# A change to a kernel

A Trainium2 kernel in raw Bass. Each change is traced through the code before it is run; then its result is given, and at the end why.

## The inputs

From the reference program:

~~~python
kernel_name = 'mk_vit_tower_d1_tok_img768_r4_91eeea'
~~~

The reference program's inputs, by name, type and shape:

~~~text
x: float32 [4, 4, 224, 224]
L0_tok_W: float32 [192, 4, 4, 4]
L0_tok_b: float32 [192]
L0_attn_Wq: float32 [192, 192]
L0_attn_bq: float32 [192]
L0_attn_Wk: float32 [192, 192]
L0_attn_bk: float32 [192]
L0_attn_Wv: float32 [192, 192]
L0_attn_bv: float32 [192]
L0_attn_alphas: float32 [12, 6]
L0_ffn_w1: float32 [768, 192]
L0_ffn_b1: float32 [768]
L0_ffn_alpha_w1: float32 [768]
L0_ffn_alpha_a1: float32 [192]
L0_ffn_w2: float32 [192, 768]
L0_ffn_b2: float32 [192]
L0_ffn_alpha_w2: float32 [192]
L0_ffn_alpha_a2: float32 [768]
~~~

## The kernel

This version passes the check below. Parts that the changes do not touch are left out, as marked.

~~~python
import math
import numpy as np
import concourse.bass as bass
from concourse import mybir
from contextlib import ExitStack
FP32 = mybir.dt.float32
BF16 = mybir.dt.bfloat16
ALU = mybir.AluOpType
ACT = mybir.ActivationFunctionType
AX = mybir.AxisListType
BATCH, CHANNELS, SIDE, PATCH = 4, 4, 224, 4
GRID = SIDE // PATCH
TOKENS = GRID * GRID
PATCH_LEN = CHANNELS * PATCH * PATCH
HIDDEN, HEADS, ORDER = 192, 12, 5
HEAD_DIM = HIDDEN // HEADS
FFN = 768
EPS = 1e-5
TILE = 448
TILES = TOKENS // TILE
UNITS = BATCH * TILES
SUB = 112
SUBS = TILE // SUB
ALL = BATCH * TOKENS
CHUNK = 128
# ... lines 26 to 29 left out
GROUPS = HEADS // GROUP
VW = HEAD_DIM + 1
# ... lines 32 to 43 left out
MAGIC = 1.5 * 2.0 ** 23
QN, QP = -8.0, 7.0
def at_least(eng, sem, value):
    if not isinstance(value, int) or value > 0:
        eng.wait_ge(sem, value)
def hold(eng, passed, sem, value):
    eng.wait_ge(sem, value)
    eng.sem_inc(passed, 1)
def token_phase(nc, pat, wt, pe, wqk, wv, bias_r, alphas, key_rows, h_d, qk_d, v_d, g_d, kb_d):
    K1 = HIDDEN - 128
    with ExitStack() as ctx:
        def sb(name, shape, dt):
            return ctx.enter_context(nc.sbuf_tensor(name, shape, dt))
        def sem(name):
            return ctx.enter_context(nc.semaphore(name))
# ... lines 59 to 63 left out
        ident = sb("ident_f", [128, 128], FP32)
# ... lines 65 to 67 left out
        mv = sb("mv", [SUB, 2, SUBS, 2], FP32)
# ... lines 69 to 81 left out
        tok_ps = ctx.enter_context(nc.psum_tensor("tok_ps", [128, 2, 512], FP32))
        xt_ps = ctx.enter_context(nc.psum_tensor("xt_ps", [128, 2, 512], FP32))
# ... lines 84 to 86 left out
        consts_in = sem("t_consts_in")
# ... lines 88 to 94 left out
        tile_in = [sem(f"t_tile_in{p}") for p in range(2)]
        tok_ready, h_done, st_done, mv_done, ve_done, sd_done, rs_done, xn_done = (
# ... lines 97 to 102 left out
        passed = sem("passed_waits")
        block = ctx.enter_context(nc.Block())
        def units(eng, first, body):
            first()
            for u in (0, 1):
                body(u, u, True)
            with eng.Fori(1, UNITS // 2 - 1) as t:
                for p in (0, 1):
                    body(2 * t + p, p, True)
            body(UNITS - 2, 0, True)
            body(UNITS - 1, 1, False)
# ... lines 114 to 116 left out
        pe_rows, h_rows, v_rows = rows(pe), rows(h_d), rows(v_d)
        @block.sync
        def _(sp):
            def load(u, p):
                if not isinstance(u, int) or u >= 2:
                    sp.wait_ge(tok_ready, u - 1)
                    sp.wait_ge(h_done, u - 1)
                    sp.sem_inc(passed, 1)
                sp.dma_start(pat_sb[0:PATCH_LEN, p, :], pat["x"][:, bass.ds(u * TILE, TILE)]).then_inc(tile_in[p], 16)
                sp.dma_start(pe_sb[:, p, :, :], pe_rows[bass.ds(u, 1), :, :, :].rearrange("u p s d -> p (u s) d")).then_inc(tile_in[p], 16)
# ... lines 127 to 148 left out
            def body(u, p, more):
                if not isinstance(u, int) or u < UNITS - 2:
                    load(u + 2, p)
                store(u, p)
# ... lines 153 to 163 left out
        def _(pe_):
            def front(u, p):
                pe_.wait_ge(tile_in[p], half(u, p) * 32 + 32)
                at_least(pe_, h_done, u)
                for s in range(SUBS):
                    mm = nc.tensor.matmul(tok_ps[0:SUB, s // 2, (s % 2) * HIDDEN:(s % 2 + 1) * HIDDEN],
                                          pat_sb[:, p, s * SUB:(s + 1) * SUB], wt_sb[:], start=True, stop=True)
                mm.then_inc(tok_ready, 1)
# ... lines 172 to 183 left out
            def turn(u, p):
                pe_.wait_ge(xn_done, SUBS * u + SUBS)
                at_least(pe_, xt_copied, 2 * u)
                for s in range(SUBS):
                    nc.tensor.transpose(xt_ps[:, 0, s * SUB:(s + 1) * SUB], xn[:, p, s, 0:128], ident[0:SUB, 0:SUB])
                    mm = nc.tensor.transpose(xt_ps[0:K1, 1, s * SUB:(s + 1) * SUB], xn[:, p, s, 128:HIDDEN], ident[0:SUB, 0:SUB])
# ... lines 190 to 213 left out
        def _(dve):
# ... lines 215 to 220 left out
            scale = 1.0 / math.sqrt(HEAD_DIM)
# ... lines 222 to 231 left out
            def front(u, p):
# ... lines 233 to 248 left out
            def normal(u, p):
                dve.wait_ge(sd_done, u + 1)
                nc.vector.reciprocal(rs[:, p, :], sd[:, p, :]).then_inc(rs_done, 1)
                dve.wait_ge(rs_done, u + 1)
                if not isinstance(u, int) or u >= 2:
                    dve.wait_ge(xt_ready, u - 1)
                for s in range(SUBS):
                    nc.vector.tensor_scalar(xn[:, p, s, :], h_sb[:, p, s, :], mv[:, p, s, 0:1], rs[:, p, s:s + 1],
                                            ALU.subtract, ALU.mult).then_inc(xn_done, 1)
            def body(u, p, more):
                if more:
                    front(u + 1, 1 - p)
                for m in range(QK_TILES):
                    i = p * QK_TILES + m
                    dve.wait_ge(hi_done, QK_TILES * u + (m + 1))
                    if not isinstance(u, int) or u >= 2:
                        dve.wait_ge(lo_done, QK_TILES * (u - 2) + (m + 1))
                    nc.vector.tensor_tensor(rest[:, i, :], qk_ps[:, i % 2, 0:TILE], parts[:, p, m, HI, :],
                                            ALU.subtract).then_inc(rest_done, 1)
                    if more and m == 0:
                        normal(u + 1, 1 - p)
# ... lines 270 to 273 left out
        def _(act):
            def front(u, p):
                act.wait_ge(ve_done, u + 1)
                if not isinstance(u, int) or u >= 2:
                    act.wait_ge(rs_done, u - 1)
                nc.scalar.activation(sd[:, p, :], ve[:, p, :], ACT.Sqrt).then_inc(sd_done, 1)
# ... lines 280 to 286 left out
            def turned(u, p):
                act.wait_ge(xt_ready, u + 1)
                if not isinstance(u, int) or u >= 2:
                    act.wait_ge(v_ready, u - 1)
                nc.scalar.copy(xt[:, p, 0, :], xt_ps[:, 0, 0:TILE]).then_inc(xt_copied, 1)
                nc.scalar.copy(xt[0:K1, p, 1, :], xt_ps[0:K1, 1, 0:TILE]).then_inc(xt_copied, 1)
# ... lines 293 to 320 left out
        def _(pool):
            for t in range(TILES):
                pool.wait_ge(g_mid, t + 1)
                nc.gpsimd.tensor_tensor(g_parts[:, LO, t * TILE:(t + 1) * TILE], g_rest[:, t % 2, :],
                                        g_parts[:, MID, t * TILE:(t + 1) * TILE], ALU.subtract).then_inc(g_done, 1)
            def body(u, p, more):
                for m in range(QK_TILES):
                    i = p * QK_TILES + m
                    pool.wait_ge(mid_done, QK_TILES * u + (m + 1))
                    nc.gpsimd.tensor_tensor(parts[:, p, m, LO, :], rest[:, i, :], parts[:, p, m, MID, :],
                                            ALU.subtract).then_inc(lo_done, 1)
            units(pool, lambda: None, body)
def attention_phase(nc, ident_d, qk_d, v_d, g_d, kb_d, ctx_d):
# ... lines 334 to 336 left out
    with ExitStack() as ctx:
        def sb(name, shape, dt):
            return ctx.enter_context(nc.sbuf_tensor(name, shape, dt))
        def sem(name):
            return ctx.enter_context(nc.semaphore(name))
        A = [sb(f"A{g}", [128, GROUP, PADDED], BF16) for g in range(GROUPS)]
        B = [sb(f"B{g}", [128, GROUP, PADDED], BF16) for g in range(GROUPS)]
        V = [sb(f"V{g}", [128, CHUNKS, GROUP, VW], FP32) for g in range(GROUPS)]
        P = sb("P", [128, 2, PAIRS, 2, TILE], FP32)
# ... lines 346 to 352 left out
        ident = sb("ident_b", [128, 128], BF16)
        st_ps = ctx.enter_context(nc.psum_tensor("st_ps", [128, PAIRS, 2, 512], FP32))
        s_ps = ctx.enter_context(nc.psum_tensor("s_ps", [128, SB, 512], FP32))
        o_ps = ctx.enter_context(nc.psum_tensor("o_ps", [128, 512], FP32))
        turn_ps = s_ps[0:GROUP * CHUNKS, 0, 0:CHUNK].bitcast(BF16)
        ident_in = sem("a_ident_in")
        ident_cast = sem("a_ident_cast")
# ... lines 360 to 365 left out
        turned, rows_done, shift_in = (sem("a_" + n) for n in ("turned", "rows_done", "shift_in"))
        st_full, p_done, pv_done, o_copied, ctx_out = (sem("a_" + n) for n in ("st_full", "p_done", "pv_done", "o_copied", "ctx_out"))
        passed = sem("a_passed_waits")
        block = ctx.enter_context(nc.Block())
# ... lines 370 to 379 left out
        def _(sp):
            sp.dma_start(ident_f[:], ident_d).then_inc(ident_in, 16)
            sp.sem_inc(ctx_out, 16)
            def load(b, g):
# ... lines 384 to 392 left out
                sp.dma_start(V[g][:, 0:CHUNKS - 1, :, :].rearrange("p c h w -> p c (h w)"),
                             v_d[bass.ds(b * TOKENS, full), cols].rearrange("(c p) w -> p c w", p=CHUNK)).then_inc(v_in[g], 16)
                sp.dma_start(V[g][0:LAST, CHUNKS - 1, :, :].rearrange("p h w -> p (h w)"),
                             v_d[bass.ds(b * TOKENS + full, LAST), cols]).then_inc(v_in[g], 16)
            def bias(g):
# ... lines 398 to 415 left out
            def store(b, n, it):
                hold(sp, passed, o_copied, n * TILES + it + 2)
                sp.dma_start(ctx_d[g_of[0], :, bass.ds(b * TOKENS + it * TILE, TILE)], ctx_sb[:]).then_inc(ctx_out, 16)
            g_of = [0]
            def body(b, g, n, left):
                g_of[0] = g
                if left == 2:
                    sp.wait_ge(pv_done, n * (TILES * CHUNKS) + 1)
                    sp.sem_inc(passed, 1)
                    load(after(b, g), (g + 2) % GROUPS)
                with sp.Fori(0, TILES - 1) as it:
                    store(b, n, it)
                if left:
                    shift_load(n + 1, (g + 1) % GROUPS)
                store(b, n, TILES - 1)
# ... lines 431 to 433 left out
        def _(pe):
            def score_max(g, base, it, i):
# ... lines 436 to 440 left out
                nc.tensor.matmul(s_ps[:, i % SB, 0:TILE], A[g][0:MAX_ROWS, h, k * CHUNK:(k + 1) * CHUNK],
                                 B[g][0:MAX_ROWS, h, bass.ds(it * TILE, TILE)], start=True, stop=True).then_inc(s_full, 1)
            def scores(g, base, it, k, pair):
# ... lines 444 to 446 left out
                for e in range(2):
                    h = 2 * pair + e
                    mm = nc.tensor.matmul(st_ps[:, pair, e, 0:TILE], B[g][:, h, k * CHUNK:(k + 1) * CHUNK],
                                          A[g][:, h, bass.ds(it * TILE, TILE)], start=True, stop=True)
                mm.then_inc(st_full, 1)
            def values(g, n_it, k):
# ... lines 453 to 455 left out
                for h in range(GROUP):
                    mm = nc.tensor.matmul(o_ps[32 * h:32 * h + VW, 0:TILE], V[g][:, k, h, :], P[:, k % 2, h // 2, h % 2, :],
                                          start=(k == 0), stop=(k == CHUNKS - 1))
                mm.then_inc(pv_done, 1)
            def turn(n):
                pe.wait_ge(lo_done, n + 1)
                for s in range(2):
                    mm = nc.tensor.transpose(turn_ps[:, s * CHUNK:(s + 1) * CHUNK], shift[:, s, :], ident[:])
                mm.then_inc(turned, 1)
            def first():
                pe.sem_inc(pv_done, 1)
                pe.wait_ge(ident_cast, 1)
# ... lines 468 to 503 left out
            def body(b, g, n, left):
# ... lines 505 to 507 left out
                hold(pe, passed, v_in[g], b * 32 + 32)
# ... lines 509 to 516 left out
            groups(pe, first, body)
        @block.scalar
        def _(act):
            act.wait_ge(ident_in, 16)
            nc.scalar.copy(ident[:], ident_f[:]).then_inc(ident_cast, 1)
            act.sem_inc(o_copied, 1)
            def body(b, g, n, left):
                with act.Fori(0, TILES) as it:
# ... lines 525 to 536 left out
                    nc.scalar.copy(ctx_sb[:], o_ps[:, 0:TILE]).then_inc(o_copied, 1)
            groups(act, lambda: None, body)
        @block.vector
        def _(dve):
            nc.vector.memset(o_ps[:], 0.0).then_inc(cleared, 1)
            dve.sem_inc(s_read, 1)
            dve.sem_inc(max_done, 1)
# ... lines 544 to 547 left out
            def tiles(m, fresh):
                dve.wait_ge(max_done, m + 1)
                for i in range(PER):
                    k, h = divmod(i, GROUP)
                    dve.wait_ge(s_full, m * PER + (i + 1))
                    nc.vector.reduce_max(tile_max[:, h, k:k + 1], s_ps[:, i % SB, 0:TILE], axis=AX.X).then_inc(s_read, 1)
# ... lines 554 to 558 left out
            def shifts(n):
                dve.wait_ge(max_done, n * TILES + (TILES + 1))
                nc.vector.tensor_scalar(neg[:], row_max[:], -1.0, None, ALU.mult).then_inc(neg_done, 1)
# ... lines 562 to 565 left out
                nc.vector.tensor_tensor(shift[:, 1, :], flat, shift[:, 0, :], ALU.subtract).then_inc(lo_done, 1)
                dve.wait_ge(turned, n + 1)
                at_least(dve, shift_in, n * 32)
                nc.vector.tensor_copy(shift_rows[:].rearrange("r s t -> r (s t)"), turn_ps[:, :]).then_inc(rows_done, 1)
            def first():
                tiles(0, True)
                with dve.Fori(1, TILES) as it:
                    tiles(it, False)
                shifts(0)
                tiles(TILES, True)
            def body(b, g, n, left):
                if left:
                    with dve.Fori(0, TILES - 1) as it:
                        tiles(n * TILES + it + (TILES + 1), False)
                    shifts(n + 1)
                if left == 2:
                    tiles(n * TILES + 2 * TILES, True)
            groups(dve, first, body)
def ffn_phase(nc, io, ident_d, ctx_d, h_d, out):
    KC = HIDDEN // 2
    MT = FFN // 128
    HALF = MT // 2
    FB = 3
    with ExitStack() as ctx:
        def sb(name, shape, dt):
            return ctx.enter_context(nc.sbuf_tensor(name, shape, dt))
        def sem(name):
            return ctx.enter_context(nc.semaphore(name))
        ident = sb("ident_f3", [128, 128], FP32)
        ident_b = sb("ident_b3", [128, 128], BF16)
        w1 = sb("w1", [128, MT, HIDDEN], FP32)
        w1q = sb("w1q", [128, MT, HIDDEN], BF16)
        w1t = sb("w1t", [KC, 2, FFN], BF16)
        w2 = sb("w2", [KC, 2, FFN], FP32)
        w2q = sb("w2q", [KC, 2, FFN], BF16)
        w2t = sb("w2t", [128, MT, HIDDEN], BF16)
        aw1 = sb("aw1", [128, MT], FP32)
        aw2 = sb("aw2", [KC, 2], FP32)
        inv1 = sb("inv1", [128, MT], FP32)
        inv2 = sb("inv2", [KC, 2], FP32)
        b1 = sb("b1", [128, MT], FP32)
        s1 = sb("s1", [128, MT], FP32)
        aa1 = sb("aa1", [128, HIDDEN], FP32)
# ... lines 609 to 614 stand in the diff
        cx = sb("cx", [128, 2, GROUPS, TILE], FP32)
        h = sb("h3", [SUB, 2, SUBS, HIDDEN], FP32)
        rec = sb("rec", [SUB, 2, SUBS, HEADS], FP32)
        att = sb("att", [SUB, 2, SUBS, HIDDEN], FP32)
# ... lines 619 to 626 stand in the diff
        y = sb("y", [SUB, SUBS, HIDDEN], FP32)
        yq = sb("yq", [SUB, SUBS, HIDDEN], FP32)
        yc = sb("yc", [SUB, SUBS, HIDDEN], BF16)
        xq = sb("xq", [SUB, SUBS, HIDDEN], BF16)
        xqt = sb("xqt", [KC, 2, TILE], BF16)
# ... lines 632 to 657 stand in the diff
            body(UNITS - 2, 0)
            body(UNITS - 1, 1)
        def from_unit(u, n):
            return not isinstance(u, int) or u >= n
        def before_last(u, n=1):
            return not isinstance(u, int) or u < UNITS - n
        h_rows = h_d.rearrange("(u s p) d -> u p s d", s=SUBS, p=SUB)
        out_rows = out.rearrange("b (u s p) d -> (b u) p s d", s=SUBS, p=SUB)
# ... lines 666 to 703 stand in the diff
                        for g in range(GROUPS):
# ... lines 705 to 741 stand in the diff
                    nc.vector.reciprocal(rec[:, p, :, :], c[:, :, 0:HEADS, HEAD_DIM]).then_inc(S["rec_done"], 1)
                    dve.wait_ge(S["rec_done"], u + 1)
                    if from_unit(u, 2):
                        dve.wait_ge(S["h2_done"], u - 1)
                    nc.vector.tensor_tensor(att[:, p, :, :].rearrange("q s (h w) -> q s h w", w=HEAD_DIM), c[:, :, 0:HEADS, 0:HEAD_DIM],
                                            rec[:, p, :, :].unsqueeze(3).to_broadcast([SUB, SUBS, HEADS, HEAD_DIM]),
                                            ALU.mult).then_inc(S["att_done"], 1)
                def statistics(u, p):
# ... lines 750 to 787 stand in the diff
                                            h[:, p, :, :].rearrange("q s d -> q (s d)"), att[:, p, :, :].rearrange("q s d -> q (s d)"),
                                            ALU.add).then_inc(S["h2_done"], 1)
                units(pool, nothing, body)
        xqt_ps = ctx.enter_context(nc.psum_tensor("xqt_ps", [KC, 2 * TILE], BF16))
        f_ps = ctx.enter_context(nc.psum_tensor("f_ps", [128, FB, 512], FP32))
        y_ps = ctx.enter_context(nc.psum_tensor("y_ps", [128, 2, 2, 512], FP32))
        block = ctx.enter_context(nc.Block())
        @block.sync
        def _(sp):
            def store(u, p):
                hold(sp, passed, S["o_done"], u + 1)
                sp.dma_start(out_rows[bass.ds(u, 1), :, :, :].rearrange("u p s d -> p (u s) d"), o[:, p, :, :]).then_inc(out_done[p], 16)
            units(sp, nothing, store)
            for p in range(2):
                sp.wait_ge(out_done[p], 16 * UNITS // 2)
        @block.tensor
        def _(pe):
            def front(u, p):
                pe.wait_ge(S["xq_done"], u + 1)
                at_least(pe, S["xqt_copied"], u)
                for c in range(2):
                    for s in range(SUBS):
                        mm = nc.tensor.transpose(xqt_ps[:, c * TILE + s * SUB:c * TILE + (s + 1) * SUB],
                                                 xq[:, s, c * KC:(c + 1) * KC], ident_b[0:SUB, 0:SUB])
                mm.then_inc(S["xqt_ready"], 1)
                pe.wait_ge(S["xqt_copied"], u + 1)
                for m in range(MT):
                    at_least(pe, S["gelu_done"], MT * u + (m - FB + 1))
                    for c in range(2):
                        mm = nc.tensor.matmul(f_ps[:, m % FB, 0:TILE], w1t[:, c, m * 128:(m + 1) * 128], xqt[:, c, :],
                                              start=(c == 0), stop=(c == 1))
                    mm.then_inc(S["f_ready"], 1)
            def body(u, p):
                if before_last(u):
                    front(u + 1, 1 - p)
                pe.wait_ge(S["hq_done"], u + 1)
                if from_unit(u, 2):
                    pe.wait_ge(S["sc_done"], u - 1)
                for s in range(SUBS):
                    for m in range(MT):
                        mm = nc.tensor.matmul(y_ps[0:SUB, p, s // 2, (s % 2) * HIDDEN:(s % 2 + 1) * HIDDEN],
                                              hq[:, m, s * SUB:(s + 1) * SUB], w2t[:, m, :], start=(m == 0), stop=(m == MT - 1))
                mm.then_inc(S["y_ready"], 1)
            units(pe, lambda: front(0, 0), body)
        @block.vector
        def _(dve):
            def normal(u, p):
                if from_unit(u, 2):
                    dve.wait_ge(S["y_done"], SUBS * (u - 1))
# ... lines 837 to 858 stand in the diff
                dve.wait_ge(S["sc_done"], u + 1)
# ... lines 860 to 901 stand in the diff
                        at_least(act, S["g_low"], 2 * (u - 1) + m // HALF + 1)
                    nc.scalar.activation(act_sb[:, m, :], f_ps[:, m % FB, 0:TILE], ACT.Gelu, bias=b1[:, m:m + 1],
# ... lines 904 to 920 stand in the diff
    v_d = nc.dram_tensor("v_scratch", [ALL, HEADS * VW], FP32).ap()
    g_d = nc.dram_tensor("g_scratch", [3, DEG * HEADS, TOKENS], BF16).ap()
    kb_d = nc.dram_tensor("kb_scratch", [32, TOKENS], BF16).ap()
    ctx_d = nc.dram_tensor("ctx_scratch", [GROUPS, 128, ALL], FP32).ap()
    token_phase(nc, {"x": io["x"], "ident": io["ident"]}, io["wt"], io["pe"], io["wqk"], io["wv"], io["bias_r"], io["alphas"],
                io["key_rows"], h_d, qk_d, v_d, g_d, kb_d)
    attention_phase(nc, io["ident"], qk_d, v_d, g_d, kb_d, ctx_d)
    ffn_phase(nc, io, io["ident"], ctx_d, h_d, out)
def position_embedding():
    pos = np.arange(TOKENS, dtype=np.float32)[:, None]
    i = np.arange(HIDDEN, dtype=np.float32)[None, :]
    angle = pos / np.power(np.float32(10000.0), (i - i % 2) / np.float32(HIDDEN))
    return np.where(np.arange(HIDDEN)[None, :] % 2 == 0, np.sin(angle), np.cos(angle)).astype(np.float32)
def chebyshev(u):
    t = [np.ones_like(u), u]
    for _ in range(2, DEG):
        t.append(2.0 * u * t[-1] - t[-2])
    return np.stack(t)
def bias_functions():
    x = np.arange(TOKENS) / (TOKENS - 1.0)
    nodes = np.cos(np.pi * (np.arange(DEG) + 0.5) / DEG)
    values = chebyshev((nodes[:, None] + 1.0) / 2.0 - x[None, :])
    weights = chebyshev(nodes) * 2.0 / DEG
    weights[0] /= 2.0
    return np.einsum("an,kni->aki", weights, values).reshape(DEG * DEG, TOKENS).astype(np.float32)
def truncate(x):
    return (np.ascontiguousarray(x, np.float32).view(np.uint32) & np.uint32(0xFFFF0000)).view(np.float32)
def key_rows():
# ... lines 949 to 952 left out
    rows = [parts[pb][a0:a0 + n] for _, pb, a0, n in BIAS_ROWS]
    return np.concatenate(rows + [np.ones((5, TOKENS), np.float32)])
def kernel(**inputs):
# ... lines 956 to 959 left out
    arrays = {
# ... lines 961 to 969 left out
        "ident": np.eye(128, dtype=np.float32),
        "w1": a["L0_ffn_w1"].reshape(FFN // 128, 128, HIDDEN).transpose(1, 0, 2),
        "w2": a["L0_ffn_w2"].reshape(2, HIDDEN // 2, FFN).transpose(1, 0, 2),
        "aw1": a["L0_ffn_alpha_w1"].reshape(FFN // 128, 128).T,
        "aw2": a["L0_ffn_alpha_w2"].reshape(2, HIDDEN // 2).T,
        "b1": a["L0_ffn_b1"].reshape(FFN // 128, 128).T,
        "aa1": np.broadcast_to(a["L0_ffn_alpha_a1"], (128, HIDDEN)),
        "aa2": np.broadcast_to(a["L0_ffn_alpha_a2"], (128, FFN)),
        "aw2r": np.broadcast_to(a["L0_ffn_alpha_w2"], (128, HIDDEN)),
        "b2r": np.broadcast_to(a["L0_ffn_b2"], (128, HIDDEN)),
    }
    nc = bacc.Bacc("TRN2", target_bir_lowering=False, num_devices=1)
    feeds, io = {}, {}
    for name, value in arrays.items():
        value = np.ascontiguousarray(value)
        feeds[f"in_{name}"] = value
        io[name] = nc.dram_tensor(f"in_{name}", value.shape, mybir.dt.from_np(value.dtype), kind="ExternalInput").ap()
    out = nc.dram_tensor("out", (BATCH, TOKENS, HIDDEN), FP32, kind="ExternalOutput").ap()
    vit_layer(nc, io, out)
    r = run_bass_kernel_spmd(nc, [feeds], core_ids=[0])
    return r.results[0]["out"]
~~~

## The check

Each version is built for the chip and then run in the instruction-level simulator with its race detector on. The run must end, and the outputs must be finite and agree with the reference within bounds. A version can fail by a data race, a semaphore race, a deadlock, NaN or inf, wrong values, a read of memory that it has not written, or a refusal by the build. The simulator fills memory that was never written with NaN and refuses most reads of bytes that still belong to an earlier tile.

## Change 1, to the kernel above

~~~diff
--- before.py
+++ after.py
@@ -609,6 +609,7 @@
         aa2 = sb("aa2", [128, FFN], FP32)
         mean_a = sb("mean_a", [128, 2], FP32)
         inv_a = sb("inv_a", [128, 2], FP32)
+        bounds = sb("bounds", [128, 2], FP32)
         magic = sb("magic", [128, 1], FP32)
         s2r = sb("s2r", [128, HIDDEN], FP32)
         b2r = sb("b2r", [128, HIDDEN], FP32)
@@ -619,8 +620,8 @@
         h2 = sb("h2", [SUB, UNITS, SUBS, HIDDEN], FP32)
         st = sb("st3", [SUB, 2, SUBS, 6], FP32)
         mv = sb("mv3", [SUB, 2, SUBS, 2], FP32)
-        mean = sb("mean3", [SUB, UNITS, SUBS], FP32)
-        var = sb("var3", [SUB, UNITS, SUBS], FP32)
+        moments = sb("moments", [SUB, UNITS, SUBS, 2], FP32)
+        mean, var = moments[:, :, :, 0], moments[:, :, :, 1]
         rstd = sb("rstd3", [SUB, UNITS, SUBS], FP32)
         newton = sb("newton", [SUB, UNITS, SUBS], FP32)
         stat = sb("stat", [SUB, 2, SUBS, 2], FP32)
@@ -632,26 +633,30 @@
         act_sb = sb("act_sb", [128, MT, TILE], FP32)
         hc = sb("hc", [128, MT, TILE], BF16)
         hq = sb("hq", [128, MT, TILE], BF16)
-        h2b = sb("h2b", [SUB, SUBS, HIDDEN], FP32)
+        h2b = sb("h2b", [SUB, 2, SUBS, HIDDEN], FP32)
         sc = sb("sc", [SUB, SUBS, HIDDEN], FP32)
         o = sb("o", [SUB, 2, SUBS, HIDDEN], FP32)
+        ident_in = sem("f_ident_in")
         consts_in = sem("f_consts_in")
         ident_cast = sem("f_ident_cast")
         link = sem("f_link")
         w_turned, w_copied = sem("f_w_turned"), sem("f_w_copied")
         ready = sem("f_ready")
-        rstd_steps, sd_done = sem("f_rstd_steps"), sem("f_sd_done")
-        tile_in = [sem(f"f_tile_in{p}") for p in range(2)]
+        var_done, rstd_steps, sd_done = sem("f_var_done"), sem("f_rstd_steps"), sem("f_sd_done")
+        cx_in = [sem(f"f_cx_in{p}") for p in range(2)]
+        h_in = [sem(f"f_h_in{p}") for p in range(2)]
         out_done = [sem(f"f_out{p}") for p in range(2)]
         names = ("c_ready", "rec_done", "att_done", "h2_done", "st_done", "mv_done", "kept", "stat_done", "y_done", "y_rounded",
-                 "y_low", "xq_done", "xqt_ready", "xqt_copied", "f_ready", "gelu_done", "clip_done", "g_rounded", "g_low", "hq_done",
+                 "y_low", "xq_done", "xqt_ready", "xqt_copied", "f_ready", "gelu_done", "g_rounded", "g_low", "hq_done",
                  "y_ready", "sc_done", "h2b_done", "o_done")
         S = {n: sem("f_" + n) for n in names}
         passed = sem("f_passed_waits")
-        def units(eng, first, body):
+        def units(eng, first, body, second=lambda: None, third=lambda: None):
             first()
             body(0, 0)
+            second()
             body(1, 1)
+            third()
             with eng.Fori(1, UNITS // 2 - 1) as t:
                 for p in (0, 1):
                     body(2 * t + p, p)
@@ -666,38 +671,26 @@
         nothing = lambda: None
         with ExitStack() as part:
             c_ps = part.enter_context(nc.psum_tensor("c_ps", [128, 2, SUBS, 512], FP32))
-            wt_ps = c_ps[:, 0, 0:2, :].bitcast(BF16)
+            w1t_ps = c_ps[:, 0, 0:2, :].bitcast(BF16)
+            w2t_ps = c_ps[:, 0, 2:4, :].bitcast(BF16)
             block = part.enter_context(nc.Block())
             @block.sync
             def _(sp):
                 def load(u, p):
                     if from_unit(u, 2):
                         sp.wait_ge(S["c_ready"], u - 1)
-                        sp.wait_ge(S["h2_done"], u - 1)
                         sp.sem_inc(passed, 1)
-                    sp.dma_start(cx[:, p, :, :], ctx_d[:, :, bass.ds(u * TILE, TILE)].rearrange("g r t -> r g t")).then_inc(tile_in[p], 16)
-                    sp.dma_start(h[:, p, :, :], h_rows[bass.ds(u, 1), :, :, :].rearrange("u p s d -> p (u s) d")).then_inc(tile_in[p], 16)
-                for dst, src in ((ident, ident_d), (w1, io["w1"]), (w2, io["w2"]), (aw1, io["aw1"]), (aw2, io["aw2"]), (b1, io["b1"]),
-                                 (aa1, io["aa1"]), (aa2, io["aa2"]), (s2r, io["aw2r"]), (b2r, io["b2r"])):
-                    sp.dma_start(dst[:], src).then_inc(consts_in, 16)
-                units(sp, nothing, load)
+                    sp.dma_start(cx[:, p, :, :], ctx_d[:, :, bass.ds(u * TILE, TILE)].rearrange("g r t -> r g t")).then_inc(cx_in[p], 16)
+                def constants():
+                    for dst, src in ((aw1, io["aw1"]), (aw2, io["aw2"]), (aa1, io["aa1"]), (aa2, io["aa2"]), (w1, io["w1"]), (w2, io["w2"]),
+                                     (b1, io["b1"]), (s2r, io["aw2r"]), (b2r, io["b2r"])):
+                        sp.dma_start(dst[:], src).then_inc(consts_in, 16)
+                units(sp, lambda: sp.dma_start(ident[:], ident_d).then_inc(ident_in, 16), load, third=constants)
             @block.tensor
             def _(pe):
-                pe.wait_ge(ident_cast, 1)
-                pe.wait_ge(link, 6)
-                for c in range(2):
-                    for m in range(MT):
-                        mm = nc.tensor.transpose(wt_ps[0:KC, c, m * 128:(m + 1) * 128], w1q[:, m, c * KC:(c + 1) * KC], ident_b[:])
-                mm.then_inc(w_turned, 1)
-                pe.wait_ge(w_copied, 1)
-                for m in range(MT):
-                    for c in range(2):
-                        at = (m % HALF) * HIDDEN + c * KC
-                        mm = nc.tensor.transpose(wt_ps[:, m // HALF, at:at + KC], w2q[:, c, m * 128:(m + 1) * 128], ident_b[0:KC, 0:KC])
-                mm.then_inc(w_turned, 1)
-                pe.wait_ge(w_copied, 2)
+                pe.wait_ge(ident_in, 16)
                 def body(u, p):
-                    pe.wait_ge(tile_in[p], (u - p) // 2 * 32 + 32)
+                    pe.wait_ge(cx_in[p], (u - p) // 2 * 16 + 16)
                     if from_unit(u, 2):
                         pe.wait_ge(S["att_done"], u - 1)
                     for s in range(SUBS):
@@ -705,37 +698,47 @@
                             mm = nc.tensor.transpose(c_ps[0:SUB, p, s, g * 128:(g + 1) * 128], cx[:, p, g, s * SUB:(s + 1) * SUB], ident[:])
                     mm.then_inc(S["c_ready"], 1)
                 units(pe, nothing, body)
+                pe.wait_ge(ident_cast, 1)
+                pe.wait_ge(link, 6)
+                pe.wait_ge(S["att_done"], UNITS)
+                for c in range(2):
+                    for m in range(MT):
+                        mm = nc.tensor.transpose(w1t_ps[0:KC, c, m * 128:(m + 1) * 128], w1q[:, m, c * KC:(c + 1) * KC], ident_b[:])
+                mm.then_inc(w_turned, 1)
+                for m in range(MT):
+                    for c in range(2):
+                        at = (m % HALF) * HIDDEN + c * KC
+                        mm = nc.tensor.transpose(w2t_ps[:, m // HALF, at:at + KC], w2q[:, c, m * 128:(m + 1) * 128], ident_b[0:KC, 0:KC])
+                mm.then_inc(w_turned, 1)
             @block.vector
             def _(dve):
-                dve.wait_ge(consts_in, 160)
-                nc.vector.memset(magic[:], MAGIC).then_inc(ready, 1)
-                nc.vector.reciprocal(inv1[:], aw1[:]).then_inc(ready, 1)
-                nc.vector.reciprocal(inv2[:], aw2[:]).then_inc(ready, 1)
-                nc.vector.reduce_sum(mean_a[:, 0:1], aa1[:], axis=AX.X).then_inc(ready, 1)
-                nc.vector.reduce_sum(mean_a[:, 1:2], aa2[:], axis=AX.X).then_inc(ready, 1)
-                dve.wait_ge(ready, 5)
-                nc.vector.tensor_scalar(mean_a[:, 0:1], mean_a[:, 0:1], 1.0 / HIDDEN, None, ALU.mult).then_inc(ready, 1)
-                nc.vector.tensor_scalar(mean_a[:, 1:2], mean_a[:, 1:2], 1.0 / FFN, None, ALU.mult).then_inc(ready, 1)
-                dve.wait_ge(ready, 7)
-                nc.vector.reciprocal(inv_a[:], mean_a[:]).then_inc(ready, 1)
-                nc.vector.tensor_scalar(s1[:], aw1[:], mean_a[:, 0:1], None, ALU.mult).then_inc(ready, 1)
-                nc.vector.tensor_scalar(s2r[:], s2r[:], mean_a[:, 1:2], None, ALU.mult).then_inc(ready, 1)
-                for m in range(MT):
-                    mm = nc.vector.tensor_scalar(w1[:, m, :], w1[:, m, :], inv1[:, m:m + 1], MAGIC, ALU.mult, ALU.add)
-                mm.then_inc(link, 1)
-                for c in range(2):
-                    mm = nc.vector.tensor_scalar(w2[:, c, :], w2[:, c, :], inv2[:, c:c + 1], MAGIC, ALU.mult, ALU.add)
-                mm.then_inc(link, 1)
-                dve.wait_ge(link, 2)
-                nc.vector.tensor_scalar(w1[:], w1[:], MAGIC + QP, MAGIC + QN, ALU.min, ALU.max).then_inc(link, 1)
-                nc.vector.tensor_scalar(w2[:], w2[:], MAGIC + QP, MAGIC + QN, ALU.min, ALU.max).then_inc(link, 1)
-                dve.wait_ge(link, 4)
-                nc.vector.tensor_scalar(w1q[:], w1[:], MAGIC, None, ALU.subtract).then_inc(link, 1)
-                nc.vector.tensor_scalar(w2q[:], w2[:], MAGIC, None, ALU.subtract).then_inc(link, 1)
-                dve.wait_ge(w_turned, 1)
-                nc.vector.tensor_copy(w1t[:], wt_ps[0:KC, :, 0:FFN]).then_inc(w_copied, 1)
-                dve.wait_ge(w_turned, 2)
-                nc.vector.tensor_copy(w2t[:].rearrange("p (a b) d -> p a (b d)", a=2), wt_ps[:, :, 0:HALF * HIDDEN]).then_inc(w_copied, 1)
+                def scales():
+                    dve.wait_ge(consts_in, 16 * 9)
+                    nc.vector.memset(magic[:], MAGIC).then_inc(ready, 1)
+                    nc.vector.reciprocal(inv1[:], aw1[:]).then_inc(ready, 1)
+                    nc.vector.reciprocal(inv2[:], aw2[:]).then_inc(ready, 1)
+                    nc.vector.reduce_sum(mean_a[:, 0:1], aa1[:], axis=AX.X).then_inc(ready, 1)
+                    nc.vector.reduce_sum(mean_a[:, 1:2], aa2[:], axis=AX.X).then_inc(ready, 1)
+                    dve.wait_ge(ready, 5)
+                    nc.vector.tensor_scalar(mean_a[:, 0:1], mean_a[:, 0:1], 1.0 / HIDDEN, None, ALU.mult).then_inc(ready, 1)
+                    nc.vector.tensor_scalar(mean_a[:, 1:2], mean_a[:, 1:2], 1.0 / FFN, None, ALU.mult).then_inc(ready, 1)
+                    dve.wait_ge(ready, 7)
+                    nc.vector.reciprocal(inv_a[:], mean_a[:]).then_inc(ready, 1)
+                    nc.vector.tensor_scalar(s1[:], aw1[:], mean_a[:, 0:1], None, ALU.mult).then_inc(ready, 1)
+                    nc.vector.tensor_scalar(s2r[:], s2r[:], mean_a[:, 1:2], None, ALU.mult).then_inc(ready, 1)
+                    dve.wait_ge(ready, 10)
+                    nc.vector.tensor_scalar(bounds[:, 0:1], inv_a[:, 1:2], 10.0, MAGIC, ALU.mult, ALU.add).then_inc(ready, 1)
+                    nc.vector.tensor_scalar(bounds[:, 1:2], inv_a[:, 1:2], -10.0, MAGIC, ALU.mult, ALU.add).then_inc(ready, 1)
+                    dve.wait_ge(ready, 12)
+                    nc.vector.tensor_scalar(bounds[:, 0:1], bounds[:, 0:1], MAGIC, QP, ALU.subtract, ALU.min).then_inc(ready, 1)
+                    nc.vector.tensor_scalar(bounds[:, 1:2], bounds[:, 1:2], MAGIC, QN, ALU.subtract, ALU.max).then_inc(ready, 1)
+                def whole_weights():
+                    dve.wait_ge(link, 2)
+                    nc.vector.tensor_scalar(w1[:], w1[:], MAGIC + QP, MAGIC + QN, ALU.min, ALU.max).then_inc(link, 1)
+                    nc.vector.tensor_scalar(w2[:], w2[:], MAGIC + QP, MAGIC + QN, ALU.min, ALU.max).then_inc(link, 1)
+                    dve.wait_ge(link, 4)
+                    nc.vector.tensor_scalar(w1q[:], w1[:], MAGIC, None, ALU.subtract).then_inc(link, 1)
+                    nc.vector.tensor_scalar(w2q[:], w2[:], MAGIC, None, ALU.subtract).then_inc(link, 1)
                 def context(u, p):
                     c = c_ps[0:SUB, p, :, :].rearrange("q s (h w) -> q s h w", w=32)
                     dve.wait_ge(S["c_ready"], u + 1)
@@ -750,38 +753,69 @@
                     dve.wait_ge(S["h2_done"], u + 1)
                     for s in range(SUBS):
                         nc.vector.bn_stats(st[:, p, s, :], h2[:, bass.ds(u, 1), s, :].rearrange("q u d -> q (u d)")).then_inc(S["st_done"], 1)
-                    hold(dve, passed, S["st_done"], SUBS * u + SUBS)
+                    dve.wait_ge(S["st_done"], SUBS * u + SUBS)
+                    if from_unit(u, 2):
+                        dve.wait_ge(S["kept"], u - 1)
+                    dve.sem_inc(passed, 1)
                     for s in range(SUBS):
                         nc.vector.bn_aggr(mv[:, p, s, :], st[:, p, s, :]).then_inc(S["mv_done"], 1)
-                    dve.wait_ge(S["mv_done"], SUBS * u + SUBS)
-                    nc.vector.tensor_copy(mean[:, bass.ds(u, 1), :].rearrange("q u s -> q (u s)"), mv[:, p, :, 0]).then_inc(S["kept"], 1)
-                    nc.vector.tensor_scalar(var[:, bass.ds(u, 1), :].rearrange("q u s -> q (u s)"), mv[:, p, :, 1], EPS, None,
-                                            ALU.add).then_inc(S["kept"], 1)
                 def body(u, p):
                     if before_last(u):
                         context(u + 1, 1 - p)
                     statistics(u, p)
-                units(dve, lambda: context(0, 0), body)
+                units(dve, lambda: context(0, 0), body, scales, whole_weights)
+                dve.wait_ge(S["kept"], UNITS)
+                nc.vector.tensor_scalar(var, var, EPS, None, ALU.add).then_inc(var_done, 1)
                 dve.wait_ge(sd_done, 1)
                 nc.vector.reciprocal(rstd[:], newton[:]).then_inc(rstd_steps, 1)
                 dve.wait_ge(rstd_steps, 1)
                 nc.vector.tensor_tensor(newton[:], rstd[:], rstd[:], ALU.mult).then_inc(rstd_steps, 1)
                 dve.wait_ge(rstd_steps, 2)
-                nc.vector.tensor_tensor(newton[:], newton[:], var[:], ALU.mult).then_inc(rstd_steps, 1)
+                nc.vector.tensor_tensor(newton[:], newton[:], var, ALU.mult).then_inc(rstd_steps, 1)
                 dve.wait_ge(rstd_steps, 3)
                 nc.vector.tensor_scalar(newton[:], newton[:], -0.5, 1.5, ALU.mult, ALU.add).then_inc(rstd_steps, 1)
                 dve.wait_ge(rstd_steps, 4)
                 nc.vector.tensor_tensor(rstd[:], rstd[:], newton[:], ALU.mult).then_inc(rstd_steps, 1)
             @block.scalar
             def _(act):
-                act.wait_ge(consts_in, 160)
-                nc.scalar.copy(ident_b[:], ident[:]).then_inc(ident_cast, 1)
-                act.wait_ge(S["kept"], 2 * UNITS)
-                nc.scalar.activation(newton[:], var[:], ACT.Sqrt).then_inc(sd_done, 1)
+                def load(u, p):
+                    if from_unit(u, 2):
+                        act.wait_ge(S["h2_done"], u - 1)
+                        act.sem_inc(passed, 1)
+                    act.dma_start(h[:, p, :, :], h_rows[bass.ds(u, 1), :, :, :].rearrange("u p s d -> p (u s) d")).then_inc(h_in[p], 16)
+                def keep(u, p):
+                    act.wait_ge(S["mv_done"], SUBS * u + SUBS)
+                    act.sem_inc(passed, 1)
+                    nc.scalar.copy(moments[:, bass.ds(u, 1), :, :].rearrange("q u s w -> q (u s w)"),
+                                   mv[:, p, :, :].rearrange("q s w -> q (s w)")).then_inc(S["kept"], 1)
+                def rounded_weights():
+                    act.wait_ge(ident_in, 16)
+                    nc.scalar.copy(ident_b[:], ident[:]).then_inc(ident_cast, 1)
+                    act.wait_ge(ready, 3)
+                    for m in range(MT):
+                        mm = nc.scalar.activation(w1[:, m, :], w1[:, m, :], ACT.Identity, bias=magic[:], scale=inv1[:, m:m + 1])
+                    mm.then_inc(link, 1)
+                    for c in range(2):
+                        mm = nc.scalar.activation(w2[:, c, :], w2[:, c, :], ACT.Identity, bias=magic[0:KC, :], scale=inv2[:, c:c + 1])
+                    mm.then_inc(link, 1)
+                def body(u, p):
+                    if before_last(u, 2):
+                        load(u + 2, p)
+                    keep(u, p)
+                def first():
+                    load(0, 0)
+                    load(1, 1)
+                units(act, first, body, second=rounded_weights)
+                act.wait_ge(var_done, 1)
+                nc.scalar.activation(newton[:], var, ACT.Sqrt).then_inc(sd_done, 1)
+                act.wait_ge(w_turned, 1)
+                nc.scalar.copy(w1t[:], w1t_ps[0:KC, :, 0:FFN]).then_inc(w_copied, 1)
+                act.wait_ge(w_turned, 2)
+                nc.scalar.copy(w2t[:].rearrange("p (a b) d -> p a (b d)", a=2), w2t_ps[:, :, 0:HALF * HIDDEN]).then_inc(w_copied, 1)
             @block.gpsimd
             def _(pool):
                 def body(u, p):
-                    pool.wait_ge(tile_in[p], (u - p) // 2 * 32 + 32)
+                    pool.wait_ge(h_in[p], (u - p) // 2 * 16 + 16)
                     pool.wait_ge(S["att_done"], u + 1)
                     pool.sem_inc(passed, 1)
                     nc.gpsimd.tensor_tensor(h2[:, bass.ds(u, 1), :, :].rearrange("q u s d -> q (u s d)"),
@@ -837,22 +871,19 @@
                 nc.vector.tensor_copy(stat[:, p, :, 0], mean[:, bass.ds(u, 1), :].rearrange("q u s -> q (u s)")).then_inc(S["stat_done"], 1)
                 nc.vector.tensor_copy(stat[:, p, :, 1], rstd[:, bass.ds(u, 1), :].rearrange("q u s -> q (u s)")).then_inc(S["stat_done"], 1)
                 dve.wait_ge(S["stat_done"], 2 * u + 2)
-                at_least(dve, S["y_rounded"], u)
                 for s in range(SUBS):
                     nc.vector.tensor_scalar(y[:, s, :], h2[:, bass.ds(u, 1), s, :].rearrange("q u d -> q (u d)"), stat[:, p, s, 0:1],
                                             stat[:, p, s, 1:2], ALU.subtract, ALU.mult).then_inc(S["y_done"], 1)
             def quantised(u, p):
+                dve.wait_ge(S["y_done"], SUBS * u + SUBS)
+                nc.vector.tensor_scalar(yq[:], y[:], inv_a[0:SUB, 0:1], MAGIC, ALU.mult, ALU.add).then_inc(S["y_rounded"], 1)
                 dve.wait_ge(S["y_rounded"], u + 1)
-                at_least(dve, S["xq_done"], u)
                 nc.vector.tensor_scalar(yc[:], yq[:], MAGIC, QP, ALU.subtract, ALU.min).then_inc(S["y_low"], 1)
                 dve.wait_ge(S["y_low"], u + 1)
                 at_least(dve, S["xqt_ready"], u)
                 nc.vector.tensor_scalar(xq[:], yc[:], QN, None, ALU.max).then_inc(S["xq_done"], 1)
             def result(u, p):
                 dve.wait_ge(S["y_ready"], u + 1)
-                at_least(dve, S["o_done"], u)
-                nc.vector.tensor_tensor(h2b[:], h2[:, bass.ds(u, 1), :, :].rearrange("q u s d -> q (u s) d"),
-                                        b2r[0:SUB, :].unsqueeze(1).to_broadcast([SUB, SUBS, HIDDEN]), ALU.add).then_inc(S["h2b_done"], 1)
                 nc.vector.tensor_tensor(
                     sc[:].rearrange("q (a b) d -> q a b d", a=2), y_ps[0:SUB, p, :, 0:2 * HIDDEN].rearrange("q a (b d) -> q a b d", b=2),
                     s2r[0:SUB, :].unsqueeze(1).unsqueeze(1).to_broadcast([SUB, 2, 2, HIDDEN]), ALU.mult).then_inc(S["sc_done"], 1)
@@ -860,42 +891,33 @@
                 dve.wait_ge(S["h2b_done"], u + 1)
                 if from_unit(u, 2):
                     dve.wait_ge(out_done[p], (u - p) // 2 * 16)
-                nc.vector.tensor_tensor(o[:, p, :, :], sc[:], h2b[:], ALU.add).then_inc(S["o_done"], 1)
-            def halves(u):
+                nc.vector.tensor_tensor(o[:, p, :, :], sc[:], h2b[:, p, :, :], ALU.add).then_inc(S["o_done"], 1)
+            def body(u, p):
                 for a in range(2):
-                    yield a, slice(a * HALF, (a + 1) * HALF), 2 * u + (a + 1)
-            def body(u, p):
-                if before_last(u):
-                    normal(u + 1, 1 - p)
-                for a, m, n in halves(u):
-                    dve.wait_ge(S["gelu_done"], MT * u + HALF * (a + 1))
-                    nc.vector.tensor_scalar(act_sb[:, m, :], act_sb[:, m, :], 10.0, -10.0, ALU.min, ALU.max).then_inc(S["clip_done"], 1)
-                if before_last(u):
-                    quantised(u + 1, 1 - p)
-                for a, m, n in halves(u):
-                    dve.wait_ge(S["g_rounded"], n)
-                    at_least(dve, S["hq_done"], u)
-                    nc.vector.tensor_scalar(hc[:, m, :], act_sb[:, m, :], MAGIC, QP, ALU.subtract, ALU.min).then_inc(S["g_low"], 1)
+                    m = slice(a * HALF, (a + 1) * HALF)
+                    dve.wait_ge(S["g_rounded"], 2 * u + (a + 1))
+                    nc.vector.tensor_scalar(hc[:, m, :], act_sb[:, m, :], MAGIC, bounds[:, 0:1], ALU.subtract, ALU.min).then_inc(S["g_low"], 1)
                 dve.wait_ge(S["g_low"], 2 * u + 2)
                 at_least(dve, S["y_ready"], u)
-                nc.vector.tensor_scalar(hq[:], hc[:], QN, None, ALU.max).then_inc(S["hq_done"], 1)
+                nc.vector.tensor_scalar(hq[:], hc[:], bounds[:, 1:2], None, ALU.max).then_inc(S["hq_done"], 1)
                 if from_unit(u, 1):
                     result(u - 1, 1 - p)
+                if before_last(u, 2):
+                    normal(u + 2, p)
+                    quantised(u + 2, p)
             def first():
-                normal(0, 0)
-                quantised(0, 0)
+                for u in range(2):
+                    normal(u, u)
+                    quantised(u, u)
             units(dve, first, body)
             result(UNITS - 1, 1)
         @block.scalar
         def _(act):
-            def front(u, p):
-                act.wait_ge(S["y_done"], SUBS * u + SUBS)
-                at_least(act, S["y_low"], u)
-                nc.scalar.activation(yq[:], y[:], ACT.Identity, bias=magic[0:SUB, :], scale=inv_a[0:SUB, 0:1]).then_inc(S["y_rounded"], 1)
-            def gelu(u, p):
+            def turned(u):
                 act.wait_ge(S["xqt_ready"], u + 1)
                 at_least(act, S["f_ready"], MT * u)
                 nc.scalar.copy(xqt[:].rearrange("q c t -> q (c t)"), xqt_ps[:, :]).then_inc(S["xqt_copied"], 1)
+            def gelu(u):
                 for m in range(MT):
                     act.wait_ge(S["f_ready"], MT * u + (m + 1))
                     if m % HALF == 0:
@@ -904,17 +926,26 @@
                                          scale=s1[:, m:m + 1]).then_inc(S["gelu_done"], 1)
             def body(u, p):
                 if before_last(u):
-                    front(u + 1, 1 - p)
+                    turned(u + 1)
                 for a in range(2):
-                    act.wait_ge(S["clip_done"], 2 * u + (a + 1))
+                    act.wait_ge(S["gelu_done"], MT * u + HALF * (a + 1))
                     v = act_sb[:, a * HALF:(a + 1) * HALF, :]
                     nc.scalar.activation(v, v, ACT.Identity, bias=magic[:], scale=inv_a[:, 1:2]).then_inc(S["g_rounded"], 1)
                 if before_last(u):
-                    gelu(u + 1, 1 - p)
+                    gelu(u + 1)
             def first():
-                front(0, 0)
-                gelu(0, 0)
+                turned(0)
+                gelu(0)
             units(act, first, body)
+        @block.gpsimd
+        def _(pool):
+            def body(u, p):
+                if from_unit(u, 2):
+                    pool.wait_ge(S["o_done"], u - 1)
+                    pool.sem_inc(passed, 1)
+                nc.gpsimd.tensor_tensor(h2b[:, p, :, :], h2[:, bass.ds(u, 1), :, :].rearrange("q u s d -> q (u s) d"),
+                                        b2r[0:SUB, :].unsqueeze(1).to_broadcast([SUB, SUBS, HIDDEN]), ALU.add).then_inc(S["h2b_done"], 1)
+            units(pool, nothing, body)
 def vit_layer(nc, io, out):
     h_d = nc.dram_tensor("h_scratch", [ALL, HIDDEN], FP32).ap()
     qk_d = nc.dram_tensor("qk_scratch", [3, QK, ALL], BF16).ap()
~~~

### Trace

1. Hunks in order, with UNITS = 4 × 7 = 28.
 - Allocations: `bounds` is new, `moments` replaces `mean3` and `var3`, and `h2b` gains a second slot.
 - Semaphores: `tile_in` splits into `cx_in` and `h_in`; `ident_in` and `var_done` are new; `clip_done` goes.
 - `units` gains `second` (after unit 0) and `third` (after unit 1).
 - First block: sync loads cx and moves the constants to `third`. PE turns the weights last. DVE runs `scales` and `whole_weights` inside its units. ACT loads h, keeps moments, rounds weights and copies w1t and w2t. Pool waits on `h_in`.
 - Second block: DVE takes over yq and drops the clip and several waits. `normal` and `quantised` run two units ahead. Pool makes `h2b`.

2. Space. The growth is 3072 bytes for `h2b` plus 8 for `bounds`; `moments` equals the old pair. `h2` is 86016 bytes and the printed tiles total about 183 KiB per partition. The Trainium skill's SBUF page gives about 208 KiB usable, so this closes.

3. Constants. Nine DMAs are listed, and `consts_in, 16 * 9` waits for all of them. Sync issues them after load(0) and load(1), which do not wait. ACT reads w1 after `ready, 3`, which stands for magic, inv1 and inv2, all behind that 144. The DVE operations complete in queue order, so count 3 names the third. This closes.

4. `link` has two incrementing engines. Can a wait be met by the wrong one? ACT gives 1 and 2. DVE waits for 2 before giving 3 and 4, and for 4 before 5 and 6. PE waits for 6. No mixture is possible.

5. First-block progress.
 - ACT in unit 0: load(2) needs `h2_done` 1, then keep(0) needs `mv_done` 4, then `rounded_weights` needs `ready` 3.
 - DVE runs context(0), context(1), statistics(0), `scales`, context(2), statistics(1), `whole_weights`. Its `link, 2` follows from ACT without any later DVE work.
 - Middle trip u=14: statistics needs `kept` 13, given by keep(12). Last trip u=27: `kept` 26 is available.
 - There is no cycle.

6. Reuse. `h[p]`: load(u) waits for `h2_done` u-1, which covers the Pool read of u-2. `mv[p]` is guarded by `kept`. `st[p]` lost the `mv_done` wait: can bn_stats(u) overwrite what bn_aggr(u-2) reads? Between them statistics(u-1) waits for its `st_done`, given by DVE operations queued after that bn_aggr. With in-order completion this covers it.

7. PSUM. `c_ps` is 16 KiB, all eight banks. The weight turns use banks 0-1 and 2-3. PE first waits for `att_done` 28, which follows every DVE read of `c_ps`. ACT reads banks 0-1 after `w_turned` 1 while PE may write banks 2-3, so no bank is shared. ACT and DVE may both read PSUM in this form; the outputs are in SBUF.

8. Moments. `mean` and `var` are stride-2 views; `(u s)` merges since 4 × 2 = 8. ACT writes all 28 units, and DVE waits for `kept` 28 before adding EPS. The Sqrt waits for `var_done`, and the multiplication by `var` follows `sd_done`. All bytes are written first.

9. Values. The clip at ±10 before a monotonic rounding equals limits round(±10·inv) joined with 7 and -8, if the scale is positive. `bounds` is written under `ready` 10 and 12 waits. The two `[128,1]` limits are fp32 pointer scalars, legal on DVE. The weights now round once in a fused operation and y rounds on DVE; differences are confined to near-ties.

10. Second-block progress. In `first`, quantised(1) needs `xqt_ready` 1, given by PE front(0) after xq(0). ACT turned(1) needs `f_ready` 6; gelu(1) needs `g_low` 1, from DVE body(0). DVE quantised(2) needs `xqt_ready` 2, which PE gives in front(1) before waiting for `hq_done` 1. In the middle, PE body(u) needs `sc_done` u-1, given by result(u-2) in DVE body(u-1). At the end body(26) and body(27) make no new y. No cycle appears.

11. Pool's h2b. Unit u waits for `o_done` u-1, so o(u-2) has read the slot. DVE waits for `h2b_done` u+1 before reading. Pool touches SBUF only. This closes.

12. Removed DVE waits, one at a time.
 - yc: yc(u) over xq(u-1). The wait on `y_rounded` now names a DVE operation queued after xq(u-1), which covers it.
 - yq: the `y_low` wait covers it. y: the `y_rounded` wait covers it.
 - hc: hc(u) over hq(u-1). result(u-2) waits for `sc_done` from a later operation; for u=1 the `stat_done` wait in normal(2) does so. Covered.
 - sc: sc(u) over the read by o(u-1). For u up to 26, body(u+1) waits for `g_low`, given by operations after o(u-1). Covered.

13. The sc case at the tail. body(27) calls result(26), whose last instruction is `nc.vector.tensor_tensor(o[:, p, :, :], sc[:], ...)`. `before_last(27, 2)` is false, so nothing follows. Then `result(UNITS - 1, 1)` waits for `y_ready` 28 and writes `sc[:]`.
 - Does `y_ready` 28 order the two? It comes from `hq_done` 28, issued before result(26), and `sc_done` 26. Neither follows o(26).
 - `h2b_done` and `out_done` are waited for only after the write.
 - The removed `at_least(dve, S["o_done"], u)` was the line that asked for `o_done` 27 here.
 So the final sc write has no semaphore after o(26)'s read of the same bytes; only queue order stands between them.

14. Whether queue order suffices. The Trainium skill's VectorE page says the next operation normally waits for the pipe to empty but that this is no data-visibility fence; its measured failures are read-after-write. It does not say how a checker treats write-after-read on one engine. The printed code guards such pairs with completion waits elsewhere, `max_done` in `tiles` and `y_done` in `normal` among them.

15. Weighing. Progress, space, operands, PSUM and values close. The one access pair that no semaphore orders is sc of unit 27 against o of unit 26. It exists on every schedule, and a detector that wants completion between same-engine instructions reports it. A detector that accepts queue order for write-after-read would let the version through. The forecast is a data race on `sc` in the last unit, with real doubt on that point.

Verdict before the run: it fails with a data race (chance of passing: 48 in 100).

### Result

The version failed with a data race.

~~~text
RaceCondition: Single-core race (core 0)
WRITE(sc) without proper synchronization with prior op READ(sc) which is DVE instruction #9754, but this WRITE is only synchronized with DVE instructions through #9753.
Prior Instruction I-17787 : DVE TensorTensor wait:S[f_out0]>=208 out=[dt.float32@o_set:[[1536, 112], [1, 768]]] in=[dt.float32@sc_set:[[768, 112], [1, 768]], dt.float32@h2b_set:[[1536, 112], [1, 768]]] op=AluOpType.add  update:S[f_o_done]++1
Current Instruction I-17789 : DVE TensorTensor wait:S[f_y_ready]>=28 out=[dt.float32@sc_set:[[768, 112], [1, 768]]] in=[dt.float32@y_ps_set+1024:[[2048, 112], [512, 2], [1, 384]], dt.float32@s2r_set:[[192, 112], [0, 2], [0, 2], [1, 192]]] op=AluOpType.mult  update:S[f_sc_done]++1
~~~

## Trying a fix

Step 13 found it: READ(sc) #9754 is the `o` addition of unit 26; the current WRITE is `sc` of unit 27, waiting only for `f_y_ready` 28 and so synchronized only through #9753. The repair must supply `o_done` 27 before that write; `result` serves every unit.

~~~diff
--- before.py
+++ after.py
@@ -885,4 +885,5 @@
             def result(u, p):
                 dve.wait_ge(S["y_ready"], u + 1)
+                at_least(dve, S["o_done"], u)
                 nc.vector.tensor_tensor(
                     sc[:].rearrange("q (a b) d -> q a b d", a=2), y_ps[0:SUB, p, :, 0:2 * HIDDEN].rearrange("q a (b d) -> q a b d", b=2),
~~~

`result(27)` now waits for 27 increments of `o_done`, the last from the very read named. In general `result(u)` waits for u, all queued earlier on DVE, so no cycle arises; unit 0 skips the wait. No space or arithmetic changes. The detector had reached the last `sc` write, and the one DVE operation after it waits for `sc_done`, `h2b_done` and `out_done`. A semaphore race or wrong values reported only at the end remain the small risk. Chance of passing: 93 in 100.

The patched version passed the check.

The pass confirms that the wait on `o_done` puts the last write of `sc` after the read; the patched version was not run on a chip. The patch cures the fault by restoring one removed wait. In units up to 26 that wait asks for completions which waits in `body` already cover, so it adds no ordering there. The pass does not test the other removed waits one at a time.

## Why change 1 failed

The rule comes from the message: a DVE write must be ordered, by a wait or an explicit drain, after an earlier DVE read of the same bytes, and queue order is not enough. Before the change `at_least(dve, S["o_done"], u)` protected the pair in every unit after the first, the tail call included. Chip harm is not settled: the stale results measured on the Trainium skill's VectorE page are reads after writes, and this pair is a write after a read.

The trace in hindsight. The forecast was right. Step 13 decided it: it named the exact pair and the removed wait. Step 14 left open whether queue order suffices for write-after-read on one engine; the message settles that the checker refuses it. Step 14's use of `max_done` as precedent rests partly on left-out lines, since the instruction that raises it per tile is not printed; `y_done` in `normal` is printed. Step 12's argument that a wait on a later DVE operation covers earlier ones fits the message's "through #9753", and the patched version passed with its other removed waits still absent.

To carry over. When same-engine waits are removed because later waits in the loop cover them, trace the peeled last call after the loop too: there the covering operations may be absent, and this race detector does not accept DVE queue order for a write after a read.
